# A change to a kernel

A Trainium2 kernel in raw Bass. Each change is traced through the code before it is run; then its result is given, and at the end why.

## The inputs

From the reference program:

~~~python
kernel_name = 'mk_lm_tower_d1_tok_ids1024_r4_8096b7'
~~~

The reference program's inputs, by name, type and shape:

~~~text
x: int32 [32, 128]
L0_tok_emb_W: float32 [256, 64]
L0_tok_emb_b: float32 [256]
L0_tok_Wq: float32 [256, 256]
L0_tok_bq: float32 [256]
L0_tok_Wk: float32 [256, 256]
L0_tok_bk: float32 [256]
L0_tok_Wv: float32 [256, 256]
L0_tok_bv: float32 [256]
L0_tok_Wo: float32 [256, 256]
L0_tok_bo: float32 [256]
L0_attn_Wq: float32 [256, 256]
L0_attn_Wk: float32 [256, 256]
L0_attn_Wv: float32 [256, 256]
L0_attn_Wbeta: float32 [256, 16]
L0_attn_Wg: float32 [256, 256]
L0_attn_Wout: float32 [256, 256]
L0_attn_ln_g: float32 [256]
L0_attn_ln_b: float32 [256]
L0_ffn_gate_w: float32 [32, 256]
L0_ffn_gate_b: float32 [32]
L0_ffn_w1: float32 [32, 257, 1024]
L0_ffn_w2: float32 [32, 1025, 256]
~~~

## The kernel

This version passes the check below. Parts that the changes do not touch are left out, as marked.

~~~python
import concourse.bass as bass
from concourse import mybir
from contextlib import ExitStack
F32 = mybir.dt.float32
I32 = mybir.dt.int32
ALU = mybir.AluOpType
ACT = mybir.ActivationFunctionType
AX = mybir.AxisListType
P = 128
B, T = 32, 128
E, C = 256, 64
H, D = 16, 16
X, HID, TOPK = 32, 1024, 8
KT = E // P
PAIRS = B // 2
HP = H // 2
GB = P // H
# ... lines 18 to 21 left out
EPS = 1e-5
BIG = 1e30
START = 16
class Chain:
    def __init__(self, eng, sem):
        self.eng, self.sem, self.base, self.k, self.i, self.per, self.first = eng, sem, 0, 0, None, 0, 0
    def value(self):
        if self.i is None:
            return self.base + self.k
        return self.i * self.per + (self.base + self.k - self.first * self.per)
    def link(self, ins):
        self.k += 1
        ins.then_inc(self.sem, 1)
        self.eng.wait_ge(self.sem, self.value())
    def enter(self, i, per, first=0):
        self.base, self.k, self.i, self.per, self.first = self.base + self.k, 0, i, per, first
    def leave(self, end):
        assert self.k == self.per, (self.k, self.per)
        self.base, self.k, self.i = self.base + (end - self.first) * self.per, 0, None
def tower(nc, a, out):
    with ExitStack() as life:
        sems = {}
        fresh = []
        def sem(name):
            assert name not in sems, name
            sems[name] = life.enter_context(nc.semaphore(name))
            if "chain" not in name:
                fresh.append(sems[name])
            return sems[name]
        def sb(ctx, name, shape, dt=F32, side=None):
            return ctx.enter_context(nc.sbuf_tensor(name, shape, dt, **({"side": side} if side else {})))
        def pb(ctx, name, width):
            return ctx.enter_context(nc.psum_tensor(name, [P, width], F32))
        def start(sp):
            for s in fresh:
                sp.sem_inc(s, START)
            fresh.clear()
        m = {"start": start}
# ... lines 60 to 66 stand in the diff
        m["h_tab"] = sb(tables, "h_tab", [P, PAIRS, E], side="right")
        m["g_tab"] = sb(tables, "g_tab", [P, PAIRS, E], side="right")
        m["onehot"] = sb(tables, "onehot", [P, PAIRS, T], side="right")
# ... lines 70 to 76 stand in the diff
        held = life.enter_context(ExitStack())
        m["tab"] = sb(held, "tab", [P, PAIRS, 4, E])
        with ExitStack() as front:
            recurrent_inputs(nc, a, m, sem, lambda n, s, d=F32: sb(front, n, s, d))
        with ExitStack() as mid:
            recurrence(nc, a, m, sem, lambda n, s, d=F32: sb(mid, n, s, d), lambda n, w: pb(mid, n, w))
        held.close()
        for name, shape in (("h2", [P, B, E]), ("picked", [P, QUADS, T]), ("merged", [P, KT, X, B]),
                            ("b1_sb", [X, HID]), ("b2_sb", [X, E])):
            m[name] = sb(life, name, shape)
        weights = life.enter_context(ExitStack())
        m["w1_sb"] = [sb(weights, "w1_sb0", [P, QB, KT, HID])]
        m["w2_sb"] = [sb(weights, "w2_sb0", [P, QB, HT, E])]
        with ExitStack() as mid:
# ... lines 91 to 95 left out
        with ExitStack() as last:
            experts(nc, a, m, sem, lambda n, s, d=F32: sb(last, n, s, d))
        weights.close()
        combine(nc, m, sem, out)
def row_statistics(nc, ch, six, mean, var, tmp, eps):
    nc.vector.tensor_tensor(tmp, six[:, :, 1], six[:, :, 4], ALU.subtract)
    nc.vector.tensor_tensor(mean, six[:, :, 1], six[:, :, 4], ALU.add)
    ch.link(nc.vector.tensor_tensor(var, six[:, :, 2], six[:, :, 5], ALU.add))
    nc.vector.scalar_tensor_tensor(tmp, tmp, 0.25, tmp, ALU.mult, ALU.mult)
# ... lines 105 to 117 stand in the diff
    ident, onehot, h_tab = m["ident"], m["onehot"], m["h_tab"]
    emb_w = sb("emb_w", [P, KT, C])
    emb_bc = sb("emb_bc", [P, KT])
    w_nat = sb("w_nat", [P, 4, KT, E])
    w_t = sb("w_t", [P, 4, KT, E])
    bqk = sb("bqk", [P, 2, KT])
    bv_b, bo_b = sb("bv_b", [P, E]), sb("bo_b", [P, E])
    tok = sb("tok", [P, PAIRS, T], I32)
    cid = sb("cid", [P, 1])
# ... lines 127 to 133 stand in the diff
    emb_t = sb("emb_t", [P, KT, P])
    q_t = sb("q_t", [P, KT, P])
    k_t = sb("k_t", [P, KT, C])
    k_heads = sb("k_heads", [P, KT, GB, C])
    v_tab = sb("v_tab", [P, E])
    v_pair = sb("v_pair", [P, HP, 2 * D + 2])
    base = sb("base", [P, E])
    score = sb("score", [P, H, C])
    with ExitStack() as ctx:
        ps = [ctx.enter_context(nc.psum_tensor(f"s_ps{i}", [P, 512], F32)) for i in range(8)]
        block = ctx.enter_context(nc.Block())
# ... lines 145 to 151 left out
        def _(sp):
            m["start"](sp)
            for s in range(2):
                src = a["x"].rearrange("(r s) t -> s r t", s=2)[s]
                sp.dma_start(tok[s * C:(s + 1) * C], src.partition_broadcast(C)).then_inc(ld_x, 16)
            for n, w in enumerate(("L0_tok_Wq", "L0_tok_Wk", "L0_tok_Wv", "L0_tok_Wo")):
                sp.dma_start(w_nat[:, n], a[w].rearrange("(k p) i -> p k i", p=P)).then_inc(ld_w, 16)
        @block.scalar
        def _(act):
            act.dma_start(emb_w[:], a["L0_tok_emb_W"].rearrange("(k p) c -> p k c", p=P)).then_inc(ld_e, 16)
            act.dma_start(emb_bc[:], a["L0_tok_emb_b"].rearrange("(k p) -> p k", p=P), allow_slow_non_contiguous=True).then_inc(ld_e, 16)
            act.dma_start(bqk[:, 0], a["L0_tok_bq"].rearrange("(k p) -> p k", p=P), allow_slow_non_contiguous=True).then_inc(ld_e, 16)
            act.dma_start(bqk[:, 1], a["L0_tok_bk"].rearrange("(k p) -> p k", p=P), allow_slow_non_contiguous=True).then_inc(ld_e, 16)
            act.dma_start(bv_b[:], bcast_rows(a["L0_tok_bv"])).then_inc(ld_e, 16)
            act.dma_start(bo_b[:], bcast_rows(a["L0_tok_bo"])).then_inc(ld_e, 16)
            for n in range(4):
                act.wait_ge(w_tp, START + n + 1)
                nc.scalar.copy(w_t[:, n], ps[n][:].rearrange("p (k o) -> p k o", k=KT)).then_inc(w_cp, 1)
            act.wait_ge(c1_ok, START + 1)
            nc.scalar.activation(cnt1[:], cnt1[:], ACT.Ln).then_inc(ln_ok, 1)
            for k in range(KT):
                act.wait_ge(s_mm, START + k + 1)
                nc.scalar.copy(score[:, k * GB:(k + 1) * GB], ps[2 + k][:].rearrange("p (h c) -> p h c", c=C))
            for k in range(2):
                act.wait_ge(c_mm, START + k + 1)
                nc.scalar.copy(logc[:, k * PAIRS // 2:(k + 1) * PAIRS // 2], ps[6 + k][:].rearrange("p (r c) -> p r c", c=C))
        @block.gpsimd
        def _(pool):
            pch = Chain(pool, sem("p_chain0"))
            pch.link(nc.gpsimd.memset(ident[:], 0.0))
            pch.link(nc.gpsimd.affine_select(out=ident[:], in_=ident[:], compare_op=ALU.not_equal, fill=1.0,
                                             base=0, pattern=[[-1, P]], channel_multiplier=1))
# ... lines 184 to 191 left out
            pch.link(nc.gpsimd.affine_select(out=col_head[:], in_=col_head[:], compare_op=ALU.is_ge, fill=0.0,
                                             base=0, pattern=[[-D, GB]], channel_multiplier=1))
            pch.link(nc.gpsimd.affine_select(out=col_head[:], in_=col_head[:], compare_op=ALU.is_ge, fill=0.0,
                                             base=D - 1, pattern=[[D, GB]], channel_multiplier=-1))
# ... lines 196 to 201 left out
            nc.gpsimd.tensor_tensor(ident64[:], ident[:, 0:C], ident[:, C:P], ALU.add).then_inc(masks, 1)
        @block.vector
        def _(dve):
# ... lines 205 to 215 left out
            nc.vector.tensor_scalar(cnt1[:], cnt[:], 1.0, None, ALU.max).then_inc(c1_ok, 1)
# ... lines 217 to 231 left out
            nc.vector.tensor_tensor(log_diag[:], ident64[:].unsqueeze(1).broadcast_to([P, PAIRS, C]),
                                    cnt1[:].unsqueeze(2).broadcast_to([P, PAIRS, C]), ALU.mult).then_inc(c_dg, 1)
# ... lines 234 to 242 left out
        def _(pe):
            pe.wait_ge(masks, START + 1)
            for n in range(4):
                pe.wait_ge(ld_w, START + 16 * 4)
                for ki in range(KT):
                    for ko in range(KT):
                        last = nc.tensor.transpose(ps[n][:, ki * E + ko * P:ki * E + (ko + 1) * P],
                                                   w_nat[:, n, ko, ki * P:(ki + 1) * P], ident[:])
# ... lines 251 to 253 left out
            for ko in range(KT):
                for ki in range(KT):
                    nc.tensor.matmul(ps[4][:, ko * P:(ko + 1) * P], w_t[:, 0, ki, ko * P:(ko + 1) * P], emb_t[:, ki],
                                     start=ki == 0, stop=ki == KT - 1)
            for ko in range(KT):
                for ki in range(KT):
                    last = nc.tensor.matmul(ps[4][:, 2 * P + ko * C:2 * P + (ko + 1) * C],
# ... lines 261 to 263 left out
            for ki in range(KT):
                nc.tensor.matmul(ps[5][:, 0:E], emb_t[:, ki], w_t[:, 2, ki], start=ki == 0, stop=ki == KT - 1)
            for k in range(KT):
                last = nc.tensor.transpose(ps[5][:, E + k * P:E + (k + 1) * P], emb_t[:, k], ident[:])
# ... lines 268 to 270 left out
            for k in range(KT):
                nc.tensor.matmul(ps[2 + k][:], q_t[:, k], k_heads[:, k].rearrange("p h c -> p (h c)"),
                                 start=True, stop=True).then_inc(s_mm, 1)
            pe.wait_ge(c_dg, START + 1)
            for k in range(2):
                nc.tensor.matmul(ps[6 + k][:], same_half[:],
                                 log_diag[:, k * PAIRS // 2:(k + 1) * PAIRS // 2].rearrange("p r c -> p (r c)"),
                                 start=True, stop=True).then_inc(c_mm, 1)
    with ExitStack() as ctx:
        def sbx(n, s):
            return ctx.enter_context(nc.sbuf_tensor(n, s, F32))
        logit = [sbx(f"logit{i}", [P, H, C]) for i in range(2)]
        prob = [sbx(f"prob{i}", [P, H * C]) for i in range(2)]
        prob_t = [sbx(f"prob_t{i}", [P, HP, P]) for i in range(2)]
        top = [sbx(f"top{i}", [P, H]) for i in range(2)]
        rden = [sbx(f"rden{i}", [P, HP, 2]) for i in range(2)]
# ... lines 287 to 293 stand in the diff
        block = ctx.enter_context(nc.Block())
        def par(name):
            return [sem(f"{name}{i}") for i in range(2)]
        lg_ok, ex_ok, pt_mm, pt_ok, cx_mm, cx_ok, ct_mm, ct_ok, y_mm, y_ok = (
            par(n) for n in ("lg_ok", "ex_ok", "pt_mm", "pt_ok", "cx_mm", "cx_ok", "ct_mm", "ct_ok", "y_mm", "y_ok"))
        sc_ok = par("sc_ok")
        TURNS = PAIRS // 2
        @block.sync
        def _(sp):
            m["start"](sp)
        @block.gpsimd
        def _(pool):
            with nc.gpsimd.Fori(0, TURNS) as i:
                for s in range(2):
                    pool.wait_ge(ex_ok[s], START + i)
                    nc.gpsimd.tensor_tensor(logit[s][:], score[:],
                                            logc[:, bass.ds(2 * i + s, 1)].broadcast_to([P, H, C]), ALU.add)\
                        .then_inc(sc_ok[s], 1)
        @block.vector
        def _(dve):
            ch = Chain(dve, sem("v_chain1"))
            def softmax_input(i, s):
                dve.wait_ge(sc_ok[s], START + i + 1)
                ch.link(nc.vector.reduce_max(top[s][:], logit[s][:], AX.X))
                nc.vector.tensor_tensor(logit[s][:], logit[s][:], top[s][:].unsqueeze(2).broadcast_to([P, H, C]),
                                        ALU.subtract).then_inc(lg_ok[s], 1)
            def finish(i, s):
                dve.wait_ge(cx_mm[s], START + i + 1)
                c = ps_c[s][:, 0:HP * (2 * D + 2)].rearrange("p (g n) -> p g n", g=HP)
                ch.link(nc.vector.reciprocal(rden[s][:], c[:, :, 2 * D:]))
                nc.vector.tensor_tensor(cx[s][:].rearrange("p (g s d) -> p g s d", s=2, d=D),
                                        c[:, :, 0:2 * D].rearrange("p g (s d) -> p g s d", d=D),
                                        rden[s][:].unsqueeze(3).broadcast_to([P, HP, 2, D]),
# ... lines 327 to 336 stand in the diff
                if older:
                    for s in range(2):
                        finish(t - 2, s)
                if new:
                    softmax_input(t, 1)
                if older:
                    for s in range(2):
# ... lines 344 to 346 left out
            with nc.vector.Fori(2, TURNS) as t:
                ch.enter(t, 2 * 4, 2)
# ... lines 349 to 353 left out
        def _(act):
# ... lines 355 to 359 left out
            def copy_prob(i, s):
                act.wait_ge(pt_mm[s], START + i + 1)
                act.wait_ge(cx_mm[s], START + i)
                nc.scalar.copy(prob_t[s][:].rearrange("p g c -> p (g c)"), ps_t[s][:]).then_inc(pt_ok[s], 1)
            def copy_context(i, s):
                act.wait_ge(ct_mm[s], START + i + 1)
                act.wait_ge(y_mm[s], START + i)
                nc.scalar.copy(cx_t[s][:].rearrange("p k c -> p (k c)"), ps_y[s][:, 0:E]).then_inc(ct_ok[s], 1)
            def step(t, new=True, old=True, older=True):
                if old:
# ... lines 370 to 386 left out
        def _(pe):
# ... lines 388 to 393 left out
            def context(i, s):
                pe.wait_ge(pt_ok[s], START + i + 1)
                pe.wait_ge(cx_ok[s], START + i)
                n = 2 * D + 2
# ... lines 398 to 401 left out
            def transpose_context(i, s):
                pe.wait_ge(cx_ok[s], START + i + 1)
                pe.wait_ge(y_ok[s], START + i)
                for k in range(KT):
                    last = nc.tensor.transpose(ps_y[s][:, k * P:(k + 1) * P], cx[s][:, k * P:(k + 1) * P], ident[:])
                last.then_inc(ct_mm[s], 1)
            def project(i, s):
                pe.wait_ge(ct_ok[s], START + i + 1)
                for k in range(KT):
                    last = nc.tensor.matmul(ps_y[s][:, E:2 * E], cx_t[s][:, k], w_t[:, 3, k],
                                            start=k == 0, stop=k == KT - 1)
                last.then_inc(y_mm[s], 1)
            def step(t, new=True, old=True):
                for s in range(2):
                    if old:
# ... lines 417 to 419 left out
                if old:
# ... lines 421 to 424 left out
            step(0, old=False)
            with nc.tensor.Fori(1, TURNS) as t:
                step(t)
            step(TURNS, new=False)
UN = 8
UNITS = PAIRS * UN
TV = 2 * PAIRS
HB = E // KT // D
# ... lines 433 to 553 stand in the diff
        @block.scalar
# ... lines 555 to 609 stand in the diff
            i, n = i + 1, n - 2 * UN
        while n < 0:
            i, n = i - 1, n + 2 * UN
        self.i, self.n = i, n
        self.u = 2 * UN * i + n
        self.pair, self.s = 2 * i + n // UN, n // UN
        self.v = 4 * i + n // 4
        self.k, self.block = n // 4 % 2, n % 4
        self.first = n % UN == 0
def recurrence(nc, a, m, sem, sb, pb):
    ident, onehot, tab, sel, rec_out = m["ident"], m["onehot"], m["tab"], m["sel"], m["rec_out"]
    xtab = [sb(f"xtab{i}", [P, D, P]) for i in range(2)]
    utab = [sb(f"utab{i}", [P, D, P]) for i in range(2)]
    hot = [sb(f"hot{i}", [P, T]) for i in range(2)]
    q_st = [sb(f"q_st{i}", [P, E]) for i in range(2)]
    q_pos = [sb(f"q_pos{i}", [P, 2, KT, T]) for i in range(2)]
    fac = [sb(f"fac{i}", [P, UT]) for i in range(2)]
    state = [sb(f"state{i}", [P, UT]) for i in range(4)]
    read = [sb(f"read{i}", [P, 2, IB, T]) for i in range(2)]
    osb = [sb(f"osb{i}", [P, 2, T]) for i in range(2)]
    ps_x = pb("ps_xf", UT)
# ... lines 631 to 633 left out
    TURNS = PAIRS // 2
    with ExitStack() as ctx:
        block = ctx.enter_context(nc.Block())
# ... lines 637 to 643 left out
        def _(sp):
            m["start"](sp)
            dst = rec_out.rearrange("(r b) (k m i) t -> r k i m b t", b=2, k=KT, i=IB)
            def store(i, w):
                v = 4 * i + w
                sp.wait_ge(oe_ok, START + v + 1)
                for ii in range(IB):
                    sp.dma_start(dst[bass.ds(2 * i + w // 2, 1), w % 2, ii].rearrange("o m b t -> (o m) b t"),
                                 osb[w % 2][32 * ii:32 * ii + 32]).then_inc(o_st[w % 2], 16)
            load_output_constants(sp, a, m, o_w)
            for w in range(4):
                store(0, w)
            for k in range(KT):
                sp.wait_ge(o_st[k], START + 64 * 2)
            load_quad(sp, m, 0)
            with nc.sync.Fori(1, TURNS) as i:
                for w in range(4):
                    store(i, w)
        @block.gpsimd
        def _(pool):
# ... lines 664 to 672 left out
            def late_updates(i, n):
# ... lines 674 to 677 left out
                nc.gpsimd.tensor_tensor(out, feat, k_feat.rearrange("p (h j) -> p h j", j=D).unsqueeze(1)
                                        .broadcast_to([P, D // 2, HB, D]), ALU.mult).then_inc(t_pool, 1)
# ... lines 680 to 689 left out
        def _(act):
            def statics(i, n):
# ... lines 692 to 696 left out
                nc.scalar.copy(q_st[x.s][:].unsqueeze(1), tab[:, bass.ds(x.pair, 1), 0]).then_inc(st_ok, 1)
# ... lines 698 to 703 left out
            def factors(i, n):
# ... lines 705 to 707 left out
                nc.scalar.activation(fac[n % 2][:].rearrange("p (n t) -> p n t", t=T)[:, :, 1:],
                                     ps_x[:].rearrange("p (n t) -> p n t", t=T)[:, :, 1:],
                                     ACT.Copy, bias=1.0, scale=-1.0).then_inc(a_ok, 1)
# ... lines 711 to 736 left out
        def _(dve):
            ch = Chain(dve, sem("v_chain4"))
            def tables(i, n, piece):
# ... lines 740 to 744 left out
                nc.vector.tensor_tensor(out, feat, ps_k[:, x.k * P:(x.k + 1) * P]
                                        .rearrange("p (h j) -> p h j", j=D).unsqueeze(1)
                                        .broadcast_to([P, D // 2, HB, D]), ALU.mult).then_inc(t_dve, 1)
# ... lines 748 to 767 left out
        def _(pe):
# ... lines 769 to 845 left out
def load_output_constants(eng, a, m, done):
# ... lines 847 to 850 left out
    for j in range(QB):
        eng.dma_start(m["gb"][j * X:(j + 1) * X], a["L0_ffn_gate_b"].unsqueeze(1)).then_inc(done, 16)
def load_quad(eng, m, i):
    eng.dma_start(m["ao"][:].rearrange("p j k t -> p (j k) t"),
                  m["rec_out"][bass.ds(QB * i, QB)].rearrange("b (k p) t -> p (b k) t", p=P)).then_inc(m["o_ld"], 16)
def recurrent_outputs(nc, a, m, sem, sb, replace_tables):
    ident, onehot, h_tab, g_tab, mhalf = m["ident"], m["onehot"], m["h_tab"], m["g_tab"], m["mhalf"]
# ... lines 858 to 863 left out
    bn = sb("bn_q", [P, QB, 6])
# ... lines 865 to 882 left out
    with ExitStack() as ctx:
# ... lines 884 to 897 left out
        pch, ch = Chain(nc.gpsimd, sem("p_chain1")), Chain(nc.vector, sem("v_chain5"))
        def sync_program(sp, tail):
# ... lines 900 to 906 left out
            for k in range(KT):
                sp.wait_ge(o_st[k], START + 64 * PAIRS)
# ... lines 909 to 920 left out
        def scalar_head(act):
            act.wait_ge(o_gwt, START + 1)
            nc.scalar.copy(gw_t[:], ps_z[:, 0, 0:KT * X].rearrange("p (k x) -> p k x", k=KT)).then_inc(o_gwt_ok, 1)
            act.wait_ge(hot_zero, START + 1)
        def scalar_program(act, tail):
# ... lines 926 to 933 left out
            def copy_picks(i):
                act.wait_ge(o_pt, START + i + 1)
                nc.scalar.copy(pm_t[:], ps_g[:, 1, 0:P]).then_inc(o_ptok, 1)
# ... lines 937 to 946 left out
            def copy_h2(i):
                for h in range(2):
                    act.wait_ge(o_h, START + 2 * i + h + 1)
                    nc.scalar.copy(h2[:, bass.ds(QB * i + 2 * h, 2)], ps_h[:, 2 * h:2 * h + 2]).then_inc(o_hc, 1)
# ... lines 951 to 953 left out
            def entries(i):
# ... lines 955 to 959 left out
                nc.scalar.copy(hq[:], h_tab[:, bass.ds(2 * i, 2)]).then_inc(o_hot, 1)
# ... lines 961 to 986 left out
        def gpsimd_program(pool, tail):
            def root(n, i):
                pool.wait_ge(o_bn[n], START + i + 1)
                nc.gpsimd.tensor_tensor(rs[:, n], ve[:, n], mhalf[:, 0:QB], ALU.pow).then_inc(o_pow[n], 1)
            def scale(i):
# ... lines 992 to 995 left out
            def keep_picks(i):
                pool.wait_ge(o_pm, START + i + 1)
                nc.gpsimd.tensor_copy(picked[:, bass.ds(i, 1)], pm[:].unsqueeze(1)).then_inc(o_pmc, 1)
# ... lines 999 to 1017 left out
        def vector_program(dve, tail):
            def statistics(src, n, i):
# ... lines 1020 to 1024 left out
                row_statistics(nc, ch, bn[:], mean[:, n], ve[:, n], tmp[:], EPS).then_inc(o_bn[n], 1)
# ... lines 1026 to 1035 left out
            def gate(i):
                dve.wait_ge(o_gt, START + i + 1)
                dve.wait_ge(o_zs, START + i + 1)
                nc.vector.tensor_tensor(z[:], z[:], ps_g[:], ALU.mult).then_inc(o_z, 1)
# ... lines 1040 to 1047 left out
            def softmax_input(i):
                dve.wait_ge(o_lg, START + i + 1)
                ch.link(nc.vector.tensor_scalar(lg[:], ps_g[:, 0, 0:T], gb[:, 0:1], None, ALU.add))
                nc.vector.tensor_reduce(nmx[:], lg[:], AX.X, ALU.max, negate=True).then_inc(o_nm, 1)
            def pick(i):
# ... lines 1053 to 1061 left out
                nc.vector.scalar_tensor_tensor(pm[:], rep[:], 0.0, pr[:], ALU.is_lt, ALU.mult).then_inc(o_pm, 1)
# ... lines 1063 to 1092 left out
        def tensor_program(pe, tail):
# ... lines 1094 to 1138 left out
            def merge(i):
                pe.wait_ge(o_pm, START + i + 1)
                nc.tensor.transpose(ps_g[:, 1, 0:P], pm[:], ident[:]).then_inc(o_pt, 1)
# ... lines 1142 to 1172 left out
        for tail in (False, True):
            if tail:
                replace_tables()
            with nc.Block() as block:
                @block.sync
                def _(sp):
                    sync_program(sp, tail)
                @block.scalar
                def _(act):
                    scalar_program(act, tail)
                @block.gpsimd
                def _(pool):
                    gpsimd_program(pool, tail)
                @block.vector
                def _(dve):
                    vector_program(dve, tail)
                @block.tensor
                def _(pe):
                    tensor_program(pe, tail)
# ... lines 1192 to 1194 left out
def load_w1(eng, a, x, h, dst, done):
    eng.dma_start(dst[:, :, h],
                  a["L0_ffn_w1"][bass.ds(x, QB), 0:E].rearrange("x (p k) n -> k p x n", k=KT)[h]).then_inc(done[h], 16)
# ... lines 1198 to 1202 left out
def experts(nc, a, m, sem, sb):
    ident, merged, exp_out = m["ident"], m["merged"], m["exp_out"]
# ... lines 1205 to 1210 left out
    with ExitStack() as ctx:
# ... lines 1212 to 1214 left out
        block = ctx.enter_context(nc.Block())
# ... lines 1216 to 1218 left out
        TURNS = X // QB // 2
        @block.scalar
        def _(act):
            def operands(i, s):
                q = 2 * i + s
                act.wait_ge(l2[s], START + 2 * i)
                nc.scalar.copy(mq[s][:], merged[:, :, bass.ds(QB * q, QB)])
                nc.scalar.copy(sel[s][:], ident[0:X, bass.ds(QB * q, QB)].unsqueeze(2)
                               .broadcast_to([X, QB, B])).then_inc(mq_ok, 1)
            def hidden(i, s):
                act.wait_ge(l1[s], START + 2 * i + 2)
                act.wait_ge(ht, START + 4 * i + 2 * s)
                nc.scalar.activation(hg[:], ps_1[s][:], ACT.Gelu).then_inc(gl, 1)
            operands(0, 0)
            operands(0, 1)
            with nc.scalar.Fori(0, TURNS - 1) as i:
                for s in range(2):
                    hidden(i, s)
                    operands(i + 1, s)
            for s in range(2):
                hidden(TURNS - 1, s)
        @block.sync
        def _(sp):
            m["start"](sp)
            def store(q):
                sp.wait_ge(eo_ok, START + q + 1)
                sp.dma_start(exp_out[:, bass.ds(QB * q, QB)].rearrange("b x e -> x b e"),
                             eo[:, bass.ds(q, 1)].rearrange("p i e -> p (i e)")).then_inc(eo_st, 16)
# ... lines 1247 to 1268 left out
        def _(dve):
            with nc.vector.Fori(0, TURNS) as i:
                for s in range(2):
                    dve.wait_ge(l2[1 - s], START + 2 * i + 2 * s)
                    for h in range(2):
                        dve.wait_ge(ht, START + 4 * i + 2 * s + h + 1)
                        half = slice(h * HT // 2, (h + 1) * HT // 2)
                        nc.vector.tensor_copy(h_t[:, half], ps_t[:, half]).then_inc(htok, 1)
                    dve.wait_ge(l2[s], START + 2 * i + 2)
                    nc.vector.tensor_copy(eo[:, bass.ds(2 * i + s, 1)], ps_2[s][:, 0:E].unsqueeze(1)).then_inc(eo_ok, 1)
        @block.tensor
        def _(pe):
# ... lines 1281 to 1330 left out
def combine(nc, m, sem, out):
    h2, picked, exp_out = m["h2"], m["picked"], m["exp_out"]
    with ExitStack() as ctx:
        def sbx(n, s):
            return ctx.enter_context(nc.sbuf_tensor(n, s, F32))
# ... lines 1336 to 1340 left out
        block = ctx.enter_context(nc.Block())
        def par(name):
            return [sem(f"{name}{i}") for i in range(2)]
        f_mm, f_add, f_out = (par(n) for n in ("z_mm", "z_add", "z_out"))
        f_ld = sem("z_ld")
        TURNS = QUADS // 2
        @block.sync
        def _(sp):
            m["start"](sp)
            src = exp_out.rearrange("(q j) x e -> (j x) q e", j=QB)
            for h in range(2):
                quads = slice(h * QUADS // 2, (h + 1) * QUADS // 2)
                sp.dma_start(oq[:, quads], src[:, quads]).then_inc(f_ld, 16)
                sp.wait_ge(f_ld, START + 16 * (h + 1))
        @block.tensor
        def _(pe):
            for q in range(QUADS):
                i, s = divmod(q, 2)
                if q % (QUADS // 2) == 0:
                    pe.wait_ge(f_ld, START + (32 if q else 16))
                pe.wait_ge(f_add[s], START + i)
                for j in range(QB):
                    rows = slice(j * X, (j + 1) * X)
                    last = nc.tensor.matmul(psx[s][j][:, 0:E], picked[rows, q], oq[rows, q], start=True, stop=True)
                last.then_inc(f_mm[s], 1)
        @block.vector
        def _(dve):
            with nc.vector.Fori(0, TURNS) as i:
                for s in range(2):
                    dve.wait_ge(f_mm[s], START + i + 1)
                    dve.wait_ge(f_out[s], START + 16 * i)
                    for j in range(QB):
                        last = nc.vector.tensor_tensor(res[s][:, bass.ds(j, 1)], psx[s][j][:, 0:E].unsqueeze(1),
                                                       h2[:, bass.ds(2 * QB * i + QB * s + j, 1)], ALU.add)
                    last.then_inc(f_add[s], 1)
        @block.scalar
        def _(act):
            dst = out.rearrange("(q j) t e -> q t j e", j=QB)
            with nc.scalar.Fori(0, TURNS) as i:
                for s in range(2):
                    act.wait_ge(f_add[s], START + i + 1)
                    act.dma_start(dst[bass.ds(2 * i + s, 1)].rearrange("q t j e -> (q t) j e"), res[s][:])\
                        .then_inc(f_out[s], 16)
            for s in range(2):
                act.wait_ge(f_out[s], START + 16 * TURNS)
# ... lines 1386 to 1404 left out
~~~

## The check

Each version is built for the chip and then run in the instruction-level simulator with its race detector on. The run must end, and the outputs must be finite and agree with the reference within bounds. A version can fail by a data race, a semaphore race, a deadlock, NaN or inf, wrong values, a read of memory that it has not written, or a refusal by the build. The simulator fills memory that was never written with NaN and refuses most reads of bytes that still belong to an earlier tile.

## Change 1, to the kernel above

~~~diff
--- before.py
+++ after.py
@@ -60,7 +60,7 @@
         m["rec_out"] = nc.dram_tensor("rec_out", [B, E, T], F32, kind="Internal").ap()
         m["exp_out"] = nc.dram_tensor("exp_out", [B, X, E], F32, kind="Internal").ap()
         m["ident"] = sb(life, "ident", [P, P])
-        m["mhalf"] = sb(life, "mhalf", [P, PAIRS])
+        m["mhalf"] = sb(life, "mhalf", [P, 2 * PAIRS])
         for name, shape in (("w_out", [P, KT, E]), ("lng", [P, E]), ("lnb", [P, E]), ("gw", [X, E]), ("gb", [P, 1])):
             m[name] = sb(life, name, shape)
         tables = life.enter_context(ExitStack())
@@ -70,7 +70,7 @@
         m["ao"] = sb(tables, "ao", [P, QB, KT, T], side="right")
         m["gq"] = sb(tables, "gq", [P, 2, E], side="right")
         m["sel"] = sb(tables, "sel", [P, 4, 32], side="right")
-        for name, shape in (("cnt", [P, PAIRS]), ("stats6", [P, PAIRS, 6]), ("same_half", [P, P])):
+        for name, shape in (("cnt", [P, PAIRS]), ("mv", [P, PAIRS, 2]), ("same_half", [P, P])):
             m[name] = sb(tables, name, shape, side="right")
         with ExitStack() as front:
             token_attention(nc, a, m, sem, lambda n, s, d=F32: sb(front, n, s, d))
@@ -105,13 +105,6 @@
     nc.vector.tensor_scalar(mean, mean, 0.5, None, ALU.mult)
     ch.link(nc.vector.tensor_scalar(var, var, 1.0 / E, eps, ALU.mult, ALU.add))
     return nc.vector.tensor_tensor(var, var, tmp, ALU.add)
-def inverse_root(nc, ch, x, y, t):
-    ch.link(nc.vector.tensor_scalar(t.bitcast(I32), x.bitcast(I32), 1, None, ALU.logical_shift_right))
-    ch.link(nc.vector.tensor_scalar(y.bitcast(I32), t.bitcast(I32), -1.0, float(0x5F3759DF), ALU.mult, ALU.add))
-    for _ in range(3):
-        ch.link(nc.vector.scalar_tensor_tensor(t, y, -0.5, y, ALU.mult, ALU.mult))
-        ch.link(nc.vector.tensor_tensor(t, t, x, ALU.mult))
-        ch.link(nc.vector.scalar_tensor_tensor(y, t, 1.5, y, ALU.add, ALU.mult))
 def bcast_rows(vec, parts=P):
     return vec.partition_broadcast(parts)
 def token_attention(nc, a, m, sem, sb):
@@ -127,7 +120,7 @@
     col_head = sb("col_head", [P, GB])
     row_half = sb("row_half", [P, 2])
     ident64 = sb("ident64", [P, C])
-    cnt, stats6, same_half = m["cnt"], m["stats6"], m["same_half"]
+    cnt, mv, same_half = m["cnt"], m["mv"], m["same_half"]
     cnt1, absent = sb("cnt1", [P, PAIRS]), sb("absent", [P, PAIRS])
     log_diag = sb("log_diag", [P, PAIRS, C])
     logc = sb("logc", [P, PAIRS, C])
@@ -287,7 +280,6 @@
         cx = [sbx(f"cx{i}", [P, E]) for i in range(2)]
         cx_t = [sbx(f"cx_t{i}", [P, KT, P]) for i in range(2)]
         bn = [sbx(f"bn{i}", [P, 6]) for i in range(2)]
-        yrow = [sbx(f"yrow{i}", [P, E]) for i in range(2)]
         ps_t = [ctx.enter_context(nc.psum_tensor(f"ps_t{i}", [P, HP * P], F32)) for i in range(2)]
         ps_c = [ctx.enter_context(nc.psum_tensor(f"ps_c{i}", [P, 512], F32)) for i in range(2)]
         ps_y = [ctx.enter_context(nc.psum_tensor(f"ps_y{i}", [P, 512], F32)) for i in range(2)]
@@ -327,10 +319,10 @@
                                         ALU.mult).then_inc(cx_ok[s], 1)
             def output(i, s, r):
                 dve.wait_ge(y_mm[s], START + i + 1)
-                ch.link(nc.vector.tensor_tensor(yrow[s][:], ps_y[s][:, E:2 * E], base[:], ALU.add))
-                ch.link(nc.vector.bn_stats(bn[s][:], yrow[s][:]))
-                nc.vector.tensor_copy(stats6[:, bass.ds(r, 1)], bn[s][:].unsqueeze(1))
-                nc.vector.tensor_copy(h_tab[:, bass.ds(r, 1)], yrow[s][:].unsqueeze(1)).then_inc(y_ok[s], 1)
+                y = h_tab[:, bass.ds(r, 1)].rearrange("p o e -> p (o e)")
+                ch.link(nc.vector.tensor_tensor(y, ps_y[s][:, E:2 * E], base[:], ALU.add))
+                ch.link(nc.vector.bn_stats(bn[s][:], y))
+                nc.vector.bn_aggr(mv[:, bass.ds(r, 1)].rearrange("p o s -> p (o s)"), bn[s][:]).then_inc(y_ok[s], 1)
             def step(t, new=True, older=True):
                 if new:
                     softmax_input(t, 0)
@@ -433,121 +425,114 @@
 IB = 4
 UT = 2 * IB * T
 def recurrent_inputs(nc, a, m, sem, sb):
-    ident, h_tab, g_tab = m["ident"], m["h_tab"], m["g_tab"]
-    cnt, stats6, same_half, tab = m["cnt"], m["stats6"], m["same_half"], m["tab"]
+    ident, h_tab, g_tab, mhalf = m["ident"], m["h_tab"], m["g_tab"], m["mhalf"]
+    cnt, mv, same_half, tab = m["cnt"], m["mv"], m["same_half"], m["tab"]
     w_all = sb("w_all", [P, KT, NPROJ])
     wn = sb("wn", [P, PAIRS])
     wm = sb("wm", [P, 2, PAIRS])
     dm = sb("dm", [P, PAIRS])
-    mean_row, var_row = sb("mean_row", [P, PAIRS]), sb("var_row", [P, PAIRS])
     ex2 = sb("ex2", [P, PAIRS])
     mean_b = sb("mean_b", [P, PAIRS])
-    varb = sb("varb", [P, PAIRS])
-    rstd_b = sb("rstd_b", [P, PAIRS])
-    mean_1 = sb("mean_1", [P, PAIRS])
-    var1 = sb("var1", [P, PAIRS])
-    rstd_1 = sb("rstd_1", [P, PAIRS])
+    varb = sb("varb", [P, 2, PAIRS])
+    rstd = sb("rstd", [P, 2, PAIRS])
+    shift_b = sb("shift_b", [P, PAIRS])
     with ExitStack() as ctx:
-        ps = ctx.enter_context(nc.psum_tensor("st_ps", [P, 2, 512], F32))
+        def sbx(n, s):
+            return ctx.enter_context(nc.sbuf_tensor(n, s, F32))
+        x1 = [sbx(f"x1_{i}", [P, E]) for i in range(2)]
+        x1_t = [sbx(f"x1_t{i}", [P, KT, P]) for i in range(2)]
+        sq = [sbx(f"sq{i}", [P, 2 * H, D]) for i in range(2)]
+        norm2 = [sbx(f"norm2_{i}", [P, 2 * H]) for i in range(2)]
+        rnorm = [sbx(f"rnorm{i}", [P, 2 * H]) for i in range(2)]
+        beta = [sbx(f"beta{i}", [P, H]) for i in range(2)]
+        sig = [sbx(f"sig{i}", [P, E]) for i in range(2)]
+        ps = [ctx.enter_context(nc.psum_tensor(f"st_ps{i}", [P, 512], F32)) for i in range(2)]
+        ps_x = [ctx.enter_context(nc.psum_tensor(f"ps_x{i}", [P, 512], F32)) for i in range(2)]
+        ps_qk = [ctx.enter_context(nc.psum_tensor(f"ps_qk{i}", [P, 2 * E], F32)) for i in range(2)]
+        ps_vg = [ctx.enter_context(nc.psum_tensor(f"ps_vg{i}", [P, 2 * E], F32)) for i in range(2)]
         block = ctx.enter_context(nc.Block())
-        ld_a, w_ok, sum_mm = (sem(n) for n in ("ld_a", "w_ok", "sum_mm"))
+        def par(name):
+            return [sem(f"{name}{i}") for i in range(2)]
+        ld_a, w_ok, sum_mm, var_ok, std_ok, sh_ok = (
+            sem(n) for n in ("ld_a", "w_ok", "sum_mm", "var_ok", "std_ok", "sh_ok"))
+        x_ok, xt_mm, xt_ok, qk_mm, vg_mm, sq_ok, bt_ok, sg_ok, nm_ok, rn_ok, vg_free, tb_ok = (
+            par(n) for n in ("x_ok", "xt_mm", "xt_ok", "qk_mm", "vg_mm", "sq_ok", "bt_ok", "sg_ok", "nm_ok", "rn_ok",
+                             "vg_free", "tb_ok"))
+        TURNS = PAIRS // 2
         @block.sync
         def _(sp):
             m["start"](sp)
             for n, w in enumerate(("L0_attn_Wq", "L0_attn_Wk", "L0_attn_Wv", "L0_attn_Wg")):
                 sp.dma_start(w_all[:, :, n * E:(n + 1) * E], a[w].rearrange("(k p) o -> p k o", p=P)).then_inc(ld_a, 16)
             sp.dma_start(w_all[:, :, 4 * E:], a["L0_attn_Wbeta"].rearrange("(k p) o -> p k o", p=P)).then_inc(ld_a, 16)
-            sp.wait_ge(ld_a, START + 16 * 5)
+        @block.gpsimd
+        def _(pool):
+            pool.wait_ge(var_ok, START + 1)
+            nc.gpsimd.tensor_tensor(rstd[:], varb[:], mhalf[:].rearrange("p (n r) -> p n r", n=2), ALU.pow)\
+                .then_inc(std_ok, 1)
+            def roots(i, s):
+                pool.wait_ge(nm_ok[s], START + i + 1)
+                pool.wait_ge(tb_ok[s], START + i)
+                nc.gpsimd.tensor_tensor(rnorm[s][:], norm2[s][:], mhalf[:], ALU.pow).then_inc(rn_ok[s], 1)
+            with nc.gpsimd.Fori(0, TURNS) as i:
+                for s in range(2):
+                    roots(i, s)
         @block.vector
         def _(dve):
-            ch = Chain(dve, sem("v_chain2"))
-            mean_r, var_r = mean_row[:], var_row[:]
-            ch.link(row_statistics(nc, ch, stats6[:], mean_r, var_r, dm[:], 0.0))
+            ch = Chain(dve, sem("v_chain3"))
+            mean_r, var_r = mv[:, :, 0], mv[:, :, 1]
             ch.link(nc.vector.tensor_scalar(wn[:], cnt[:], 1.0 / T, None, ALU.mult))
             nc.vector.tensor_tensor(wm[:, 0], wn[:], mean_r, ALU.mult).then_inc(w_ok, 1)
             dve.wait_ge(sum_mm, START + 1)
-            ch.link(nc.vector.tensor_copy(mean_b[:], ps[:, 0, 0:PAIRS]))
-            ch.link(nc.vector.tensor_tensor(dm[:], mean_r, mean_b[:], ALU.subtract))
+            ch.link(nc.vector.tensor_tensor(dm[:], mean_r, ps[0][:, 0:PAIRS], ALU.subtract))
             ch.link(nc.vector.tensor_tensor(ex2[:], dm[:], dm[:], ALU.mult))
             ch.link(nc.vector.tensor_tensor(ex2[:], ex2[:], var_r, ALU.add))
             nc.vector.tensor_tensor(wm[:, 1], wn[:], ex2[:], ALU.mult).then_inc(w_ok, 1)
+            nc.vector.tensor_copy(mean_b[:], ps[0][:, 0:PAIRS])
             dve.wait_ge(sum_mm, START + 2)
-            ch.link(nc.vector.tensor_scalar(varb[:], ps[:, 1, 0:PAIRS], EPS, None, ALU.add))
-            inverse_root(nc, ch, varb[:], rstd_b[:], ex2[:])
-            ch.link(nc.vector.tensor_tensor(mean_1[:], dm[:], rstd_b[:], ALU.mult))
-            ch.link(nc.vector.tensor_tensor(var1[:], var_r, rstd_b[:], ALU.mult))
-            ch.link(nc.vector.tensor_tensor(var1[:], var1[:], rstd_b[:], ALU.mult))
-            ch.link(nc.vector.tensor_scalar(var1[:], var1[:], EPS, None, ALU.add))
-            inverse_root(nc, ch, var1[:], rstd_1[:], ex2[:])
-        @block.tensor
-        def _(pe):
-            for n in range(2):
-                pe.wait_ge(w_ok, START + n + 1)
-                nc.tensor.matmul(ps[:, n, 0:PAIRS], same_half[:], wm[:, n], start=True, stop=True).then_inc(sum_mm, 1)
-    with ExitStack() as ctx:
-        def sbx(n, s):
-            return ctx.enter_context(nc.sbuf_tensor(n, s, F32))
-        x1 = [sbx(f"x1_{i}", [P, E]) for i in range(2)]
-        x1_t = [sbx(f"x1_t{i}", [P, KT, P]) for i in range(2)]
-        raw = [sbx(f"raw{i}", [P, 2 * E]) for i in range(2)]
-        sq = [sbx(f"sq{i}", [P, 2 * H, D]) for i in range(2)]
-        norm2 = [sbx(f"norm2_{i}", [P, 2 * H]) for i in range(2)]
-        newton = [sbx(f"newton{i}", [P, 2 * H]) for i in range(2)]
-        rnorm = [sbx(f"rnorm{i}", [P, 2 * H]) for i in range(2)]
-        beta = [sbx(f"beta{i}", [P, H]) for i in range(2)]
-        sig = [sbx(f"sig{i}", [P, E]) for i in range(2)]
-        ps_x = [ctx.enter_context(nc.psum_tensor(f"ps_x{i}", [P, 512], F32)) for i in range(2)]
-        ps_qk = ctx.enter_context(nc.psum_tensor("ps_qk", [P, 2 * E], F32))
-        ps_vg = ctx.enter_context(nc.psum_tensor("ps_vg", [P, 2 * E], F32))
-        block = ctx.enter_context(nc.Block())
-        def par(name):
-            return [sem(f"{name}{i}") for i in range(2)]
-        x_ok, xt_mm, xt_ok, pj_mm, sq_ok, sg_ok, tb_ok = (
-            par(n) for n in ("x_ok", "xt_mm", "xt_ok", "pj_mm", "sq_ok", "sg_ok", "tb_ok"))
-        vg_free = par("vg_free")
-        TURNS = PAIRS // 2
-        @block.vector
-        def _(dve):
-            ch = Chain(dve, sem("v_chain3"))
+            ch.link(nc.vector.tensor_scalar(varb[:, 0], ps[1][:, 0:PAIRS], EPS, None, ALU.add))
+            nc.vector.scalar_tensor_tensor(varb[:, 1], varb[:, 0], EPS, var_r, ALU.mult, ALU.add).then_inc(var_ok, 1)
+            dve.wait_ge(std_ok, START + 1)
+            nc.vector.scalar_tensor_tensor(shift_b[:], mean_b[:], -1.0, rstd[:, 0], ALU.mult, ALU.mult)\
+                .then_inc(sh_ok, 1)
             def rows(i, s, r):
-                h = h_tab[:, bass.ds(r, 1)]
-                ch.link(nc.vector.tensor_scalar(h, h, mean_b[:, bass.ds(r, 1)], rstd_b[:, bass.ds(r, 1)],
-                                                ALU.subtract, ALU.mult))
                 dve.wait_ge(xt_mm[s], START + i)
-                nc.vector.tensor_scalar(x1[s][:].unsqueeze(1), h, mean_1[:, bass.ds(r, 1)], rstd_1[:, bass.ds(r, 1)],
-                                        ALU.subtract, ALU.mult).then_inc(x_ok[s], 1)
-            def values(i, s, r):
-                dve.wait_ge(sg_ok[s], START + i + 1)
-                nc.vector.tensor_tensor(tab[:, bass.ds(r, 1), 3].rearrange("p o (h d) -> p (o h) d", d=D),
-                                        ps_vg[:, 0:E].rearrange("p (h d) -> p h d", d=D),
-                                        beta[s][:].unsqueeze(2).broadcast_to([P, H, D]), ALU.mult)
-                nc.vector.tensor_tensor(g_tab[:, bass.ds(r, 1)], ps_vg[:, E:].unsqueeze(1), sig[s][:].unsqueeze(1), ALU.mult)\
-                    .then_inc(vg_free[s], 1)
+                nc.vector.tensor_scalar(x1[s][:].unsqueeze(1), h_tab[:, bass.ds(r, 1)], mv[:, bass.ds(r, 1), 0],
+                                        rstd[:, 1, bass.ds(r, 1)], ALU.subtract, ALU.mult).then_inc(x_ok[s], 1)
             def norms(i, s):
                 dve.wait_ge(sq_ok[s], START + i + 1)
+                dve.wait_ge(rn_ok[s], START + i)
                 ch.link(nc.vector.reduce_sum(norm2[s][:], sq[s][:], AX.X))
-                ch.link(nc.vector.tensor_scalar(norm2[s][:], norm2[s][:], 1e-24, None, ALU.max))
-                inverse_root(nc, ch, norm2[s][:], rnorm[s][:], newton[s][:])
+                nc.vector.tensor_scalar(norm2[s][:], norm2[s][:], 1e-24, None, ALU.max).then_inc(nm_ok[s], 1)
+            def values(i, s, r):
+                dve.wait_ge(bt_ok[s], START + i + 1)
+                nc.vector.tensor_tensor(tab[:, bass.ds(r, 1), 3].rearrange("p o (h d) -> p (o h) d", d=D),
+                                        ps_vg[s][:, 0:E].rearrange("p (h d) -> p h d", d=D),
+                                        beta[s][:].unsqueeze(2).broadcast_to([P, H, D]), ALU.mult)
+                dve.wait_ge(sg_ok[s], START + i + 1)
+                nc.vector.tensor_tensor(g_tab[:, bass.ds(r, 1)], ps_vg[s][:, E:].unsqueeze(1), sig[s][:].unsqueeze(1),
+                                        ALU.mult).then_inc(vg_free[s], 1)
             def table(i, s, r):
+                dve.wait_ge(rn_ok[s], START + i + 1)
                 ch.link(nc.vector.tensor_tensor(
                     tab[:, bass.ds(r, 1), 0:2].rearrange("p o j (h d) -> p (o j h) d", d=D),
-                    raw[s][:].rearrange("p (h d) -> p h d", d=D),
+                    ps_qk[s][:].rearrange("p (h d) -> p h d", d=D),
                     rnorm[s][:].unsqueeze(2).broadcast_to([P, 2 * H, D]), ALU.mult))
                 nc.vector.tensor_tensor(tab[:, bass.ds(r, 1), 2].rearrange("p o (h d) -> p (o h) d", d=D),
                                         tab[:, bass.ds(r, 1), 1].rearrange("p o (h d) -> p (o h) d", d=D),
                                         beta[s][:].unsqueeze(2).broadcast_to([P, H, D]), ALU.mult).then_inc(tb_ok[s], 1)
             def step(t, new=True, old=True):
                 for s in range(2):
+                    if old:
+                        norms(t - 1, s)
                     if new:
                         rows(t, s, 2 * t + s)
-                for s in range(2):
                     if old:
                         values(t - 1, s, 2 * (t - 1) + s)
-                        norms(t - 1, s)
                         table(t - 1, s, 2 * (t - 1) + s)
             step(0, old=False)
             with nc.vector.Fori(1, TURNS) as t:
-                ch.enter(t, 2 * (1 + 13 + 1), 1)
+                ch.enter(t, 2 * 2, 1)
                 step(t)
             ch.leave(TURNS)
             step(TURNS, new=False)
@@ -555,55 +540,67 @@
         def _(act):
             def copy_rows(i, s):
                 act.wait_ge(xt_mm[s], START + i + 1)
-                act.wait_ge(pj_mm[s], START + i)
+                act.wait_ge(qk_mm[s], START + i)
+                act.wait_ge(vg_mm[s], START + i)
                 nc.scalar.copy(x1_t[s][:].rearrange("p k c -> p (k c)"), ps_x[s][:, 0:E]).then_inc(xt_ok[s], 1)
-            def squares(i, s):
-                act.wait_ge(pj_mm[s], START + i + 1)
+            def activations(i, s):
+                act.wait_ge(qk_mm[s], START + i + 1)
                 act.wait_ge(tb_ok[s], START + i)
-                nc.scalar.activation(beta[s][:], ps_x[s][:, E:E + H], ACT.Sigmoid)
-                nc.scalar.activation(sig[s][:], ps_vg[:, E:], ACT.Sigmoid).then_inc(sg_ok[s], 1)
-                nc.scalar.copy(raw[s][:], ps_qk[:])
-                nc.scalar.square(sq[s][:], ps_qk[:].rearrange("p (h d) -> p h d", d=D)).then_inc(sq_ok[s], 1)
+                nc.scalar.square(sq[s][:], ps_qk[s][:].rearrange("p (h d) -> p h d", d=D)).then_inc(sq_ok[s], 1)
+                act.wait_ge(vg_mm[s], START + i + 1)
+                nc.scalar.activation(beta[s][:], ps[s][:, 0:H], ACT.Sigmoid).then_inc(bt_ok[s], 1)
+                nc.scalar.activation(sig[s][:], ps_vg[s][:, E:], ACT.Sigmoid).then_inc(sg_ok[s], 1)
+            def hidden_rows(i, s, r):
+                h = h_tab[:, bass.ds(r, 1)].rearrange("p o e -> p (o e)")
+                nc.scalar.activation(h, h, ACT.Identity, bias=shift_b[:, bass.ds(r, 1)], scale=rstd[:, 0, bass.ds(r, 1)])
             def step(t, new=True, old=True):
                 for s in range(2):
-                    if old:
-                        squares(t - 1, s)
                     if new:
                         copy_rows(t, s)
+                    if old:
+                        activations(t - 1, s)
+                        hidden_rows(t - 1, s, 2 * (t - 1) + s)
+            act.wait_ge(sh_ok, START + 1)
             step(0, old=False)
             with nc.scalar.Fori(1, TURNS) as t:
                 step(t)
             step(TURNS, new=False)
         @block.tensor
         def _(pe):
+            for n in range(2):
+                pe.wait_ge(w_ok, START + n + 1)
+                nc.tensor.matmul(ps[n][:, 0:PAIRS], same_half[:], wm[:, n], start=True, stop=True).then_inc(sum_mm, 1)
+            pe.wait_ge(ld_a, START + 16 * 5)
             def transpose_rows(i, s):
                 pe.wait_ge(x_ok[s], START + i + 1)
-                pe.wait_ge(sg_ok[s], START + i)
+                pe.wait_ge(xt_ok[s], START + i)
                 for k in range(KT):
                     last = nc.tensor.transpose(ps_x[s][:, k * P:(k + 1) * P], x1[s][:, k * P:(k + 1) * P], ident[:])
                 last.then_inc(xt_mm[s], 1)
             def project(i, s):
                 pe.wait_ge(xt_ok[s], START + i + 1)
-                pe.wait_ge(sq_ok[1 - s], START + i + s)
-                pe.wait_ge(vg_free[1 - s], START + i + s)
-                for dst, lo, n in ((ps_qk[:], 0, 2 * E), (ps_vg[:], 2 * E, 2 * E), (ps_x[s][:, E:E + H], 4 * E, H)):
+                pe.wait_ge(tb_ok[s], START + i)
+                for k in range(KT):
+                    last = nc.tensor.matmul(ps_qk[s][:], x1_t[s][:, k], w_all[:, k, 0:2 * E],
+                                            start=k == 0, stop=k == KT - 1)
+                last.then_inc(qk_mm[s], 1)
+                pe.wait_ge(bt_ok[s], START + i)
+                pe.wait_ge(vg_free[s], START + i)
+                for dst, lo, n in ((ps[s][:, 0:H], 4 * E, H), (ps_vg[s][:], 2 * E, 2 * E)):
                     for k in range(KT):
                         last = nc.tensor.matmul(dst, x1_t[s][:, k], w_all[:, k, lo:lo + n],
                                                 start=k == 0, stop=k == KT - 1)
-                last.then_inc(pj_mm[s], 1)
+                last.then_inc(vg_mm[s], 1)
             def step(t, new=True, old=True):
                 for s in range(2):
+                    if new:
+                        transpose_rows(t, s)
                     if old:
                         project(t - 1, s)
-                    if new:
-                        transpose_rows(t, s)
             step(0, old=False)
             with nc.tensor.Fori(1, TURNS) as t:
                 step(t)
             step(TURNS, new=False)
-        @block.sync
-        def _(sp):
-            m["start"](sp)
 class Unit:
     def __init__(self, i, n):
         while n >= 2 * UN:
~~~

### Trace

1. Hunks in order.
 - `mhalf` grows from [P, 16] to [P, 32].
 - `stats6` becomes `mv` [P, 16, 2].
 - `inverse_root` goes.
 - `token_attention` drops `yrow`; `output` writes `h_tab` directly and ends in `bn_aggr` into `mv`, which increments `y_ok[s]`.
 - `recurrent_inputs` merges two blocks into one. PSUM becomes `ps`, `ps_x`, `ps_qk`, `ps_vg`, two each. New semaphores are `var_ok, std_ok, sh_ok, qk_mm, vg_mm, bt_ok, nm_ok, rn_ok`. A gpsimd program does the `pow`.
 - The scalar program gains `hidden_rows`, which rewrites `h_tab`. The orders inside `step` change on vector, scalar and tensor.

2. `output`: the add into `y` is linked, `bn_stats` is linked, then `bn_aggr` reads `bn[s]`. Links per turn for each s are softmax 1, finish 1, output 2, so 8 in all, matching `ch.enter(t, 2 * 4, 2)`. `y_ok[s]` comes after the linked read of `ps_y[s]`, so the next transpose into that bank is ordered. `mv` is written for every r before the later block reads it.

3. Does the folded arithmetic agree? The old x1 is (h0 - mean_r) * rstd_b / sqrt(var_r * rstd_b^2 + EPS), which equals (h0 - mean_r) / sqrt(var_r + EPS * varb). The new `varb[:, 1]` is `varb[:, 0] * EPS + var_r`, the same quantity. `hidden_rows` gives h * rstd - mean_b * rstd, as before. The fill of `mhalf` is in unprinted lines, so whether all 32 columns are filled cannot be read here.

4. Setup of the merged block. PE waits `w_ok` 17, writes `ps[0]` and raises `sum_mm` to 17. The vector engine reads `ps[0]`, computes `wm[:, 1]` and raises `w_ok` to 18. PE writes `ps[1]`, a different bank, while `mean_b` is copied from `ps[0]`. The `varb[:, 0]` link stands behind the `mean_b` copy. gpsimd waits `var_ok` 17 and raises `std_ok`; the vector engine computes `shift_b` and raises `sh_ok`. This prefix completes. PE also waits `ld_a >= 16 + 80`, matching five DMAs. The START increment covers all these names, since they are created before the sync program.

5. PSUM total: eight tensors of 512 fp32 each, 2 KiB apiece, fill exactly eight banks. SBUF in this phase holds `tab` 64 KiB, `h_tab` and `g_tab` 16 KiB each, `onehot` 8 KiB, `w_all` about 8 KiB and small items, far below 208 KiB.

6. First trip, t = 0, `old=False`.
 - Vector: `rows(0, 0)` waits `xt_mm[0] >= 16` and raises `x_ok[0]` to 17; `rows(0, 1)` does the same for s = 1.
 - PE: `transpose_rows(0, 0)` and `(0, 1)` raise `xt_mm[0]` and `xt_mm[1]` to 17.
 - Scalar: `copy_rows(0, 0)` and `(0, 1)` raise both `xt_ok` to 17.
 All three reach their loops.

7. Second trip, t = 1, s = 0. What does each engine meet first?
 - Vector: `if old: norms(t - 1, s)` precedes `rows`. `norms(0, 0)` has `dve.wait_ge(sq_ok[s], START + i + 1)`, so `sq_ok[0] >= 17`.
 - Scalar: `if new: copy_rows(t, s)` precedes `activations`. `copy_rows(1, 0)` has `act.wait_ge(xt_mm[s], START + i + 1)`, so `xt_mm[0] >= 18`.
 - PE: `if new: transpose_rows(t, s)` precedes `project`. `transpose_rows(1, 0)` has `pe.wait_ge(x_ok[s], START + i + 1)`, so `x_ok[0] >= 18`.

8. Who can supply these values? `sq_ok[0]` is incremented only by the square in `activations(0, 0)`, which the scalar program places after `copy_rows(1, 0)`. `xt_mm[0] = 18` comes only from `transpose_rows(1, 0)`, held on `x_ok[0]`. `x_ok[0] = 18` comes only from `rows(1, 0)`, which the vector program places after `norms(0, 0)`. That closes a cycle: vector waits for scalar, scalar for PE, PE for vector.

9. Could an off-by-one dissolve it? After t = 0, `x_ok[0]` and `xt_mm[0]` are 17: one START of 16 and one increment. The scalar wait for i = 1 is 16 + 1 + 1 = 18. `sq_ok[0]` is 16. None of the three conditions is met. Could another instruction pass ahead? Waits sit in each sequencer's own stream, and control instructions run there in order, so nothing behind a blocked wait is issued. PE pulling weight loads ahead would not help, since `project(0, 0)` is behind its wait too and `sq_ok` still needs the scalar engine. In the replaced code scalar did `squares(t - 1, s)` before `copy_rows(t, s)`, and the vector step did all `rows` before any old work; both ways out are gone.

10. gpsimd does not break it: `roots(0, 0)` waits `nm_ok[0] >= 17`, which comes from the blocked `norms(0, 0)`. It is a fourth engine left waiting.

11. Remaining places, for a schedule that got further. `table` reads `ps_qk[s]` after `rn_ok`, which follows `sq_ok`, so the scalar read is over. `hidden_rows(i)` rewrites `h_tab` after `copy_rows(i)`, and the chain `x_ok`, `xt_mm` orders it behind the vector read. Vector links per trip are 2 for each s, matching `2 * 2`.

12. `values` is less clean. It waits only `bt_ok[s]` and then reads `ps_vg[s][:, 0:E]`, while the scalar sigmoid may be reading `ps_vg[s][:, E:]`. Both halves are one 2 KiB bank. The Trainium skill's PSUM page says that reads by two engines of one bank and quadrant at once also raise a collision. The wait on `sg_ok[s]` comes only before the second multiplication. Neither access is reached, because both need `activations(0, s)`.

13. Weighing. The cycle in steps 7 and 8 holds on every schedule and is met at the first looped trip. The bank overlap of step 12 is only possible, and lies behind it. The forecast is that the run stops in the merged block with vector, scalar, PE and gpsimd all waiting.

Verdict before the run: it deadlocks (chance of passing: 2 in 100).

### Result

The version deadlocked.

~~~text
DeadlockException: Deadlock detected!
simulate(): machine quiescent with 5 timeline(s) still parked — deadlock:
  Core 0: ACT waits for PE, PE waits for DVE, DVE waits for ACT.
  The program has branches, so an instruction said to be still to come may never run.
  Core 0: ACT is stuck at I-940 (RegisterAlu, just before kernel.py:545): xt_mm0 (Sem151) is 17 and must be >= 18. PE I-1037 (Matmult, kernel.py:578) would add 1, but comes 2 instructions after I-1034, where PE is stuck.
  Core 0: PE is stuck at I-1034 (RegisterAlu, just before kernel.py:578): x_ok0 (Sem149) is 17 and must be >= 18. DVE I-756 (TensorScalarPtr, kernel.py:500) would add 1, but comes 6 instructions after I-746, where DVE is stuck.
  Core 0: DVE is stuck at I-746 (RegisterAlu, just before kernel.py:505): sq_ok0 (Sem159) is 16 and must be >= 17. ACT I-948 (Activation, kernel.py:549) would add 1, but comes 5 instructions after I-940, where ACT is stuck; 1 more instruction would add to it.
  Core 0: PL is stuck at I-705 (RegisterAlu, just before kernel.py:476): nm_ok0 (Sem165) is 16 and must be >= 17. DVE I-754 (TensorScalarPtr, kernel.py:506) would add 1, but comes 3 instructions after I-746, where DVE is stuck; 1 more instruction would add to it.
  Core 0: SP is stuck at I-1098 (EventSemaphore, just after kernel.py:467): barrier_Pool_Activation_PE_DVE_SP_release (Sem97) is 0 and must be >= 1. PL I-1101 (EventSemaphore, just before kernel.py:675) would add 4, but comes 9 instructions after I-705, where PL is stuck; 5 more instructions would add to it.
~~~

## Trying a fix

Steps 7 and 8 found it: `sq_ok0` 16 of 17 holds DVE, `x_ok0` 17 of 18 PE, `xt_mm0` 17 of 18 ACT. `norms` placed before `rows` set it off; `rows` must go first. Step 12's exposed bank overlap needs `sg_ok` before both `ps_vg` reads.

~~~diff
--- before.py
+++ after.py
@@ -507,8 +507,8 @@
             def values(i, s, r):
                 dve.wait_ge(bt_ok[s], START + i + 1)
+                dve.wait_ge(sg_ok[s], START + i + 1)
                 nc.vector.tensor_tensor(tab[:, bass.ds(r, 1), 3].rearrange("p o (h d) -> p (o h) d", d=D),
                                         ps_vg[s][:, 0:E].rearrange("p (h d) -> p h d", d=D),
                                         beta[s][:].unsqueeze(2).broadcast_to([P, H, D]), ALU.mult)
-                dve.wait_ge(sg_ok[s], START + i + 1)
                 nc.vector.tensor_tensor(g_tab[:, bass.ds(r, 1)], ps_vg[s][:, E:].unsqueeze(1), sig[s][:].unsqueeze(1),
                                         ALU.mult).then_inc(vg_free[s], 1)
@@ -524,9 +524,8 @@
             def step(t, new=True, old=True):
                 for s in range(2):
-                    if old:
-                        norms(t - 1, s)
                     if new:
                         rows(t, s, 2 * t + s)
                     if old:
+                        norms(t - 1, s)
                         values(t - 1, s, 2 * (t - 1) + s)
                         table(t - 1, s, 2 * (t - 1) + s)
~~~

`rows(t, s)` needs only the previous trip's transpose. It frees `transpose_rows(t, s)`; `project(t - 1, s)` then meets counts already reached, so `copy_rows` and `activations` run and `norms` gets `sq_ok`. For s = 1 every old s = 0 step is already served. `sg_ok` rises without vector help after `bt_ok`, so the moved wait closes no cycle. Chain links stay at four. The remaining risk is the unprinted fill of `mhalf` and numerical bounds, never yet tested. Chance of passing: 88 in 100.

The patched version passed the check.

The run confirms that the reordered `step` has no deadlock and that values agree (not run on a chip). It cures the fault. "`rows` must go first" is too strong: `activations` before `copy_rows` together with `project` before `transpose_rows` would also free `norms` (not run). The `sg_ok` wait, not tested alone, gives up the overlap of the first multiplication in `values` with the scalar sigmoid of `ps_vg[s]`.

## Why change 1 failed

The rule comes from the code and the message: a stream blocked in a wait never issues the increment behind it. Before the change there were two ways out of this cycle: the vector step did all its `rows` before any old work, and the scalar step did `squares` before `copy_rows` while PE did `project` before `transpose_rows`. The second way needs both of its orders, since `squares` waits for `project`. A chip would hang too. The Trainium skill's page on debugging hangs names unsatisfiable semaphore waits as a cause.

The trace in hindsight. Steps 7 and 8 decided it, with the values of step 9 and the further wait of step 10; these hold. The wait of SP on the block's barrier went unnamed. Step 9 names the old order of the scalar step as a way out but leaves out the PE order on which it rested.

Step 3 left the fill of `mhalf` open because it is in left-out lines. The passing run of the patched version bears out the values, though it does not print the fill.

The bank overlap of step 12 was never reached in the failing version, and the patched version orders it away. Whether the simulator would have reported it was not run.

To carry over. When a change reorders new and old work inside the pipelined steps of several engines, write down the first wait of each engine that its counts do not yet satisfy, with its value. Follow the awaited increment to the wait that it stands behind, and so on. An increment may stand behind another engine's wait, but the chain must end at one that can be issued and must not return to a wait already passed. Repeat this as the waits are met, through the looped trip and the last step.
